# Attention work queues: when the next head group's preparation starts, when pending follow-up work is flushed, and how the interleaving budget is split

A Trainium2 kernel in Tile, reviewed for correctness before it was run.

## The reference

~~~python
import numpy as np
import jax
import jax.numpy as jnp
def _softmax(x, axis=-1):
    return jax.nn.softmax(x, axis=axis)
def _gelu(x):
    return jax.nn.gelu(x, approximate=True)
def _silu(x):
    return jax.nn.silu(x)
def _sigmoid(x):
    return jax.nn.sigmoid(x)
def _layernorm(x, axis=-1, eps=1e-05):
    m = jnp.mean(x, axis=axis, keepdims=True)
    v = jnp.var(x, axis=axis, keepdims=True)
    return (x - m) / jnp.sqrt(v + eps)
def _scatter_add(tgt, idx, src, axis=0):
    return tgt.at[idx].add(src)
def _segment_sum(src, seg, n):
    return jax.ops.segment_sum(src, seg, n)
kernel_name = 'mk_macaron_d1_jaxref_r4_b155b3'
def setup_inputs(seed: int=0):
    np.random.seed(seed)
    _w = jnp.asarray
    def _L0_attn_setup():
        import jax, jax.numpy as jnp
        import numpy as np
        E = 256
        H = 16
        D = E // H
        K = 4
        MAX_SEQ = 2048
        ROPE_BASE = 10000.0
        SCALE = D ** (-0.5)
        def rotate_half(x):
            half = x.shape[-1] // 2
            return jnp.concatenate([-x[..., half:], x[..., :half]], axis=-1)
        def _rope_cache():
            inv_freq = 1.0 / ROPE_BASE ** (jnp.arange(0, D, 2, dtype=jnp.float32) / D)
            t = jnp.arange(MAX_SEQ, dtype=jnp.float32)
            freqs = jnp.outer(t, inv_freq)
            emb = jnp.concatenate([freqs, freqs], axis=-1)
            return (jnp.cos(emb), jnp.sin(emb))
        key = jax.random.key(seed)
        ks = jax.random.split(key, 6)
        B, S = (2, 512)
        w_scale = E ** (-0.5)
        return {'x': jax.random.normal(ks[0], (B, S, E), dtype=jnp.float32), 'Wq': jax.random.normal(ks[1], (E, E), dtype=jnp.float32) * w_scale, 'Wk': jax.random.normal(ks[2], (E, E), dtype=jnp.float32) * w_scale, 'Wv': jax.random.normal(ks[3], (E, E), dtype=jnp.float32) * w_scale, 'Wr': jax.random.normal(ks[4], (E, H * K), dtype=jnp.float32) * w_scale, 'Wo': jax.random.normal(ks[5], (E, E), dtype=jnp.float32) * w_scale}
    _L0_attn_in = _L0_attn_setup()
    def _L0_ffn_setup():
        import math
        import jax, jax.numpy as jnp
        import numpy as np
        D_MODEL = 256
        NUM_EXPERTS = 8
        D_FF_EXPERT = max(64, int(D_MODEL * 4 * 0.25))
        THRESHOLD = 0.9
        CAP_FACTOR = 1.0
        INIT_STD = 0.02
        def _xmoe_route(probs):
            N, E = probs.shape
            order = jnp.argsort(-probs, axis=-1)
            p_sorted = jnp.take_along_axis(probs, order, axis=-1)
            csum = jnp.cumsum(p_sorted, axis=-1)
            reached = (csum >= THRESHOLD).at[:, -1].set(True)
            k_idx = jnp.argmax(reached, axis=-1)
            select_prefix = jnp.arange(E)[None, :] <= k_idx[:, None]
            rows = jnp.arange(N)[:, None]
            assign_mask = jnp.zeros((N, E), dtype=bool).at[rows, order].set(select_prefix)
            rank = jnp.arange(1, E + 1, dtype=probs.dtype)[None, :]
            R_sorted = jnp.where(select_prefix, p_sorted - rank, jnp.full_like(p_sorted, -1000000000.0))
            R = jnp.zeros((N, E), dtype=probs.dtype).at[rows, order].set(R_sorted)
            capacity = int(math.ceil(N / E) * CAP_FACTOR)
            C = min(capacity, N)
            tok_order = jnp.argsort(-R, axis=0)
            topC = tok_order[:C, :]
            keep = jnp.zeros((N, E), dtype=bool).at[topC, jnp.arange(E)[None, :]].set(True)
            final_mask = assign_mask & keep
            return jnp.where(final_mask, probs, jnp.zeros_like(probs))
        key = jax.random.key(seed)
        k_x, k_g, k_w1, k_w2 = jax.random.split(key, 4)
        B, T = (4, 512)
        x = jax.random.normal(k_x, (B, T, D_MODEL), dtype=jnp.float32)
        bound = 1.0 / math.sqrt(D_MODEL)
        gate_w = jax.random.uniform(k_g, (NUM_EXPERTS, D_MODEL), minval=-bound, maxval=bound, dtype=jnp.float32)
        w1 = INIT_STD * jax.random.normal(k_w1, (NUM_EXPERTS, D_FF_EXPERT, D_MODEL), dtype=jnp.float32)
        w2 = INIT_STD * jax.random.normal(k_w2, (NUM_EXPERTS, D_MODEL, D_FF_EXPERT), dtype=jnp.float32)
        return {'x': x, 'gate_w': gate_w, 'w1': w1, 'w2': w2}
    _L0_ffn_in = _L0_ffn_setup()
    _d = {'L0_attn_x': _L0_attn_in['x'], 'L0_attn_Wq': _L0_attn_in['Wq'], 'L0_attn_Wk': _L0_attn_in['Wk'], 'L0_attn_Wv': _L0_attn_in['Wv'], 'L0_attn_Wr': _L0_attn_in['Wr'], 'L0_attn_Wo': _L0_attn_in['Wo'], 'L0_ffn_gate_w': _L0_ffn_in['gate_w'], 'L0_ffn_w1': _L0_ffn_in['w1'], 'L0_ffn_w2': _L0_ffn_in['w2']}
    _x0 = _d['L0_attn_x']
    _d['L0_attn_x'] = jax.random.normal(jax.random.fold_in(jax.random.key(seed), 1), (4, 2048, 256), dtype=_x0.dtype)
    del _x0
    return _d
def reference(L0_attn_x, L0_attn_Wq, L0_attn_Wk, L0_attn_Wv, L0_attn_Wr, L0_attn_Wo, L0_ffn_gate_w, L0_ffn_w1, L0_ffn_w2):
    def _L0_attn_ref(x, Wq, Wk, Wv, Wr, Wo):
        import jax, jax.numpy as jnp
        import numpy as np
        E = 256
        H = 16
        D = E // H
        K = 4
        MAX_SEQ = 2048
        ROPE_BASE = 10000.0
        SCALE = D ** (-0.5)
        def rotate_half(x):
            half = x.shape[-1] // 2
            return jnp.concatenate([-x[..., half:], x[..., :half]], axis=-1)
        def _rope_cache():
            inv_freq = 1.0 / ROPE_BASE ** (jnp.arange(0, D, 2, dtype=jnp.float32) / D)
            t = jnp.arange(MAX_SEQ, dtype=jnp.float32)
            freqs = jnp.outer(t, inv_freq)
            emb = jnp.concatenate([freqs, freqs], axis=-1)
            return (jnp.cos(emb), jnp.sin(emb))
        B, S, _ = x.shape
        q = (x @ Wq).reshape(B, S, H, D).transpose(0, 2, 1, 3)
        k = (x @ Wk).reshape(B, S, H, D).transpose(0, 2, 1, 3)
        v = (x @ Wv).reshape(B, S, H, D).transpose(0, 2, 1, 3)
        logits = (x @ Wr).reshape(B, S, H, K).transpose(0, 2, 1, 3)
        node_probs = jax.nn.softmax(logits, axis=-1)
        expected_pos = jnp.cumsum(node_probs, axis=2) - node_probs
        cos_c, sin_c = _rope_cache()
        pos = jnp.clip(expected_pos, 0.0, MAX_SEQ - 1)
        pf = pos.astype(jnp.int32)
        pc = jnp.minimum(pf + 1, MAX_SEQ - 1)
        frac = (pos - pf.astype(pos.dtype))[..., None]
        cos = cos_c[pf] + frac * (cos_c[pc] - cos_c[pf])
        sin = sin_c[pf] + frac * (sin_c[pc] - sin_c[pf])
        cos_w = jnp.einsum('bhsk,bhskd->bhsd', node_probs, cos)
        sin_w = jnp.einsum('bhsk,bhskd->bhsd', node_probs, sin)
        q_r = q * cos_w + rotate_half(q) * sin_w
        k_r = k * cos_w + rotate_half(k) * sin_w
        node_w = jnp.einsum('bhik,bhjk->bhij', node_probs, node_probs)
        scores = jnp.einsum('bhid,bhjd->bhij', q_r, k_r) * SCALE
        scores = scores + jnp.log(node_w + 1e-08)
        causal = jnp.tril(jnp.ones((S, S), dtype=bool))
        scores = jnp.where(causal[None, None], scores, -jnp.inf)
        attn = jax.nn.softmax(scores, axis=-1)
        out = jnp.einsum('bhij,bhjd->bhid', attn, v)
        out = out.transpose(0, 2, 1, 3).reshape(B, S, E)
        return out @ Wo
    def _L0_ffn_ref(x, gate_w, w1, w2):
        import math
        import jax, jax.numpy as jnp
        import numpy as np
        D_MODEL = 256
        NUM_EXPERTS = 8
        D_FF_EXPERT = max(64, int(D_MODEL * 4 * 0.25))
        THRESHOLD = 0.9
        CAP_FACTOR = 1.0
        INIT_STD = 0.02
        def _xmoe_route(probs):
            N, E = probs.shape
            order = jnp.argsort(-probs, axis=-1)
            p_sorted = jnp.take_along_axis(probs, order, axis=-1)
            csum = jnp.cumsum(p_sorted, axis=-1)
            reached = (csum >= THRESHOLD).at[:, -1].set(True)
            k_idx = jnp.argmax(reached, axis=-1)
            select_prefix = jnp.arange(E)[None, :] <= k_idx[:, None]
            rows = jnp.arange(N)[:, None]
            assign_mask = jnp.zeros((N, E), dtype=bool).at[rows, order].set(select_prefix)
            rank = jnp.arange(1, E + 1, dtype=probs.dtype)[None, :]
            R_sorted = jnp.where(select_prefix, p_sorted - rank, jnp.full_like(p_sorted, -1000000000.0))
            R = jnp.zeros((N, E), dtype=probs.dtype).at[rows, order].set(R_sorted)
            capacity = int(math.ceil(N / E) * CAP_FACTOR)
            C = min(capacity, N)
            tok_order = jnp.argsort(-R, axis=0)
            topC = tok_order[:C, :]
            keep = jnp.zeros((N, E), dtype=bool).at[topC, jnp.arange(E)[None, :]].set(True)
            final_mask = assign_mask & keep
            return jnp.where(final_mask, probs, jnp.zeros_like(probs))
        B, T, D = x.shape
        N = B * T
        xf = x.reshape(N, D)
        probs = jax.nn.softmax(xf @ gate_w.T, axis=-1)
        scores_sel = _xmoe_route(probs)
        h = jax.nn.gelu(jnp.einsum('nd,efd->enf', xf, w1), approximate=False)
        y_e = jnp.einsum('enf,edf->end', h, w2)
        y = jnp.einsum('ne,end->nd', scores_sel, y_e)
        return y.reshape(B, T, D)
    x = L0_attn_x
    x = x + 0.5 * _L0_ffn_ref(_layernorm(x, axis=-1), L0_ffn_gate_w, L0_ffn_w1, L0_ffn_w2)
    x = x + _L0_attn_ref(_layernorm(x, axis=-1), L0_attn_Wq, L0_attn_Wk, L0_attn_Wv, L0_attn_Wr, L0_attn_Wo)
    x = x + 0.5 * _L0_ffn_ref(_layernorm(x, axis=-1), L0_ffn_gate_w, L0_ffn_w1, L0_ffn_w2)
    return x
_drawn_inputs = setup_inputs
def setup_inputs(seed=0):
    import zlib
    import numpy as np
    out = dict(_drawn_inputs(seed))
    spreads = {}
    factors = {'L0_ffn_gate_w': 4.147, 'L0_ffn_w1': 3.983, 'L0_ffn_w2': 3.862}
    for name, (base, spread) in spreads.items():
        noise = np.random.default_rng([zlib.crc32(name.encode()), seed]).standard_normal(out[name].shape)
        drawn = base * np.exp(spread * noise) if base else spread * noise
        out[name] = jnp.asarray(drawn.astype(out[name].dtype))
    for name, factor in factors.items():
        out[name] = (out[name] * factor).astype(out[name].dtype)
    return out
~~~

## The kernel before

This version deadlocked:

~~~text
DeadlockException: Deadlock detected!
Tile xs_o_11911 (needed by I-11912, InstDMACopy from kernel.py::681) is waiting for a slot of tag 'xs_o' (without tag= or offset=, a tile's tag is its name) of pool 'att' (bufs=1); all of that tag's slots are held by xs_o_11504.
Tile xn_11282 (needed by I-11283, InstTensorScalarPtr from kernel.py::354) is waiting for a slot of tag 'xn' (without tag= or offset=, a tile's tag is its name) of pool 'att' (bufs=2); all of that tag's slots are held by xn_11220, xn_11239.
Tile xs_11352 (needed by I-11353, InstDMACopy from kernel.py::324) is waiting for a slot of tag 'xs' (without tag= or offset=, a tile's tag is its name) of pool 'att' (bufs=2); all of that tag's slots are held by xs_11218, xs_11280.
Tile node_6860 (needed by I-6869, InstTensorCopy from kernel.py::389) is waiting for a slot of tag 'node' (without tag= or offset=, a tile's tag is its name) of pool 'att' (bufs=2); all of that tag's slots are held by node_4303, node_4694.
Tile sc_7005 (needed by I-7006, InstMatmult from kernel.py::552) is waiting for a slot of tag 'ring' of pool 'ps_rg' (bufs=5); all of that tag's slots are held by ps_a_6862, ps_a_6902, ps_a_6935, ps_a_6968, ps_a_6997.
If the tiles on a line above must be live at the same time, raise bufs= for their tag or give some of them another tag.
  line 823, in kernel: build(nc, B, S, arrays)
  line 799, in build: with tile.TileContext(nc) as tc:
~~~

~~~python
import math
from contextlib import ExitStack
import numpy as np
import concourse.bass as bass
import concourse.tile as tile
from concourse import mybir
from concourse._compat import with_exitstack
F32 = mybir.dt.float32
AF = mybir.ActivationFunctionType
ALU = mybir.AluOpType
AX = mybir.AxisListType
PSUM = bass.MemoryType.PSUM
DRAM = bass.MemoryType.DRAM
P = 128
E = 256
H, D, K = 16, 16, 4
HG = 4
NG = H // HG
NF = D // 2
NX, FF = 8, 256
THRESHOLD = 0.9
EPS = 1e-5
MAX_POS = 2047.0
GW = 3 * HG * D + HG * K
NEG = -3.0e38
ROUND = 8388608.0
TWO_PI_HI = 6.28125
TWO_PI_LO = 2.0 * math.pi - TWO_PI_HI
PI_DOWN = 3.1415925
C_ID, C_TRI, C_BLK, C_CAUSAL, C_ROPE, C_END = 0, 128, 256, 384, 512, 512 + 3 * NF
def constants():
    c = np.zeros((P, C_END), np.float32)
    r = np.arange(P)
    c[:, C_ID:C_TRI] = np.eye(P)
    c[:, C_TRI:C_BLK] = r[:, None] < r[None, :]
    c[:, C_BLK:C_CAUSAL] = r[:, None] % NX == r[None, :] % NX
    c[:, C_CAUSAL:C_ROPE] = np.where(r[None, :] <= r[:, None], 0.0, NEG)
    inv = (1.0 / 10000.0 ** (np.arange(0, D, 2, dtype=np.float64) / D)).astype(np.float32)
    c[:, C_ROPE : C_ROPE + NF] = inv
    c[:, C_ROPE + NF : C_ROPE + 2 * NF] = np.cos(inv.astype(np.float64)) - 1.0
    c[:, C_ROPE + 2 * NF :] = np.sin(inv.astype(np.float64))
    return c
@with_exitstack
def macaron_kernel(
    ctx: ExitStack,
    tc: tile.TileContext,
    x: bass.AP,
    w_att: bass.AP,
    w_o: bass.AP,
    w_gate: bass.AP,
    w_1: bass.AP,
    w_2: bass.AP,
    consts: bass.AP,
    out: bass.AP,
    B: int,
):
    nc = tc.nc
    N = x.shape[0]
    S = N // B
    NT = N // P
    TB = S // P
    NI = S // 512
    TPR = NT // 16
    CAP = math.ceil(N / NX)
    cpool = ctx.enter_context(tc.tile_pool(name="const", bufs=1))
    dpool = ctx.enter_context(tc.tile_pool(name="dram", bufs=1, space=DRAM))
    cst = cpool.tile([P, C_END], F32, name="cst")
    nc.sync.dma_start(out=cst, in_=consts)
    ident = cst[:, C_ID:C_TRI]
    tri = cst[:, C_TRI:C_BLK]
    blk = cst[:, C_BLK:C_CAUSAL]
    causal = cst[:, C_CAUSAL:C_ROPE]
    inv_f = cst[:, C_ROPE : C_ROPE + NF]
    cos_1 = cst[:, C_ROPE + NF : C_ROPE + 2 * NF]
    sin_1 = cst[:, C_ROPE + 2 * NF : C_END]
    ones = cpool.tile([P, P], F32, name="ones")
    nc.vector.memset(ones, 1.0)
    eps = cpool.tile([P, 1], F32, name="eps")
    nc.vector.memset(eps, EPS)
    half_pi = cpool.tile([P, 1], F32, name="half_pi")
    nc.vector.memset(half_pi, math.pi / 2)
    x_1 = [dpool.tile([S, E], F32, name=f"x_1_{b}") for b in range(B)]
    x_2 = [dpool.tile([S, E], F32, name=f"x_2_{b}") for b in range(B)]
    def rows(ap, t, n):
        return ap[t * P : (t + n) * P, :].rearrange("(t p) d -> p t d", p=P)
    def bcast(ap, shape):
        return ap.to_broadcast(shape)
    def norm_transposed(pool, psum, src, n, dst):
        stats = pool.tile([P, n, 6], F32, name="stats", tag="stats")
        mv = pool.tile([P, n, 2], F32, name="mv", tag="mv")
        for i in range(n):
            nc.vector.bn_stats(out=stats[:, i, :], in_=src[:, i, :])
            nc.vector.bn_aggr(out=mv[:, i, :], in_=stats[:, i, :])
        rstd = pool.tile([P, n], F32, name="rstd", tag="rstd")
        nc.scalar.activation(rstd, mv[:, :, 1], AF.Sqrt, bias=eps)
        nc.vector.reciprocal(rstd, rstd)
        for i in range(0, n, 2):
            xn = pool.tile([P, 2, E], F32, name="xn", tag="xn", bufs=2)
            ps = psum.tile([P, 2, 2 * P], F32, name="ps_t", tag="misc")
            for j in range(2):
                nc.vector.tensor_scalar(
                    xn[:, j, :], src[:, i + j, :], mv[:, i + j, 0:1], rstd[:, i + j : i + j + 1],
                    ALU.subtract, ALU.mult,
                )
                for c in range(2):
                    nc.tensor.transpose(
                        ps[:, c, j * P : (j + 1) * P], xn[:, j, c * P : (c + 1) * P], ident
                    )
            nc.scalar.copy(dst[:, :, i * P : (i + 2) * P], ps)
            yield
    def exclusive_scan(pool, src, n, w, tag):
        a = pool.tile([P, n, w], F32, name="scan", tag=tag, bufs=2)
        nc.vector.memset(a[:, 0:1, :], 0.0)
        nc.vector.tensor_copy(a[:, 1:n, :], src[:, 0 : n - 1, :])
        s = 1
        while s < n:
            nxt = pool.tile([P, n, w], F32, name="scan", tag=tag, bufs=2)
            nc.vector.tensor_copy(nxt[:, 0:s, :], a[:, 0:s, :])
            nc.vector.tensor_tensor(nxt[:, s:n, :], a[:, s:n, :], a[:, 0 : n - s, :], ALU.add)
            a = nxt
            s *= 2
        return a
    def route(pool, psum, logits, score):
        full = [P, NT, NX]
        prob = pool.tile(full, F32, name="prob")
        col = pool.tile([P, NT], F32, name="col")
        nc.vector.tensor_reduce(col, logits, AX.X, ALU.max)
        nc.vector.tensor_tensor(prob, logits, bcast(col.unsqueeze(2), full), ALU.subtract)
        nc.scalar.activation(prob, prob, AF.Exp)
        nc.vector.tensor_reduce(col, prob, AX.X, ALU.add)
        nc.vector.reciprocal(col, col)
        nc.vector.tensor_tensor(prob, prob, bcast(col.unsqueeze(2), full), ALU.mult)
        rank = pool.tile(full, F32, name="rank")
        before = pool.tile(full, F32, name="before")
        CH = min(16, NT)
        for c in range(0, NT, CH):
            pc = prob[:, c : c + CH, :]
            ahead = pool.tile([P, CH, NX, NX], F32, name="ahead", tag="ahead")
            for e in range(NX):
                nc.vector.tensor_tensor(
                    ahead[:, :, 0 : e + 1, e], bcast(pc[:, :, e : e + 1], [P, CH, e + 1]),
                    pc[:, :, 0 : e + 1], ALU.is_gt,
                )
                if e + 1 < NX:
                    nc.vector.tensor_tensor(
                        ahead[:, :, e + 1 : NX, e], bcast(pc[:, :, e : e + 1], [P, CH, NX - e - 1]),
                        pc[:, :, e + 1 : NX], ALU.is_ge,
                    )
            nc.vector.tensor_reduce(rank[:, c : c + CH, :], ahead, AX.X, ALU.add)
            nc.gpsimd.tensor_tensor(
                ahead, ahead, bcast(pc.unsqueeze(2), [P, CH, NX, NX]), ALU.mult
            )
            nc.vector.tensor_reduce(before[:, c : c + CH, :], ahead, AX.X, ALU.add)
        sel = pool.tile(full, F32, name="sel")
        nc.vector.tensor_scalar(sel, before, THRESHOLD, None, ALU.is_lt)
        nc.vector.tensor_scalar(rank, rank, 1.0, None, ALU.add)
        nc.vector.tensor_tensor(rank, prob, rank, ALU.subtract)
        nc.vector.tensor_tensor(rank, rank, sel, ALU.mult)
        nc.vector.tensor_scalar(sel, sel, 1.0, 1e9, ALU.subtract, ALU.mult)
        by_row = pool.tile([P, TPR, 16, NX], F32, name="by_row")
        nc.vector.tensor_tensor(
            by_row.rearrange("p g r e -> p r g e"), rank.rearrange("p (r g) e -> p r g e", g=TPR),
            sel.rearrange("p (r g) e -> p r g e", g=TPR), ALU.add,
        )
        ranked = pool.tile([P, TPR * P], F32, name="ranked")
        ps = psum.tile([P, 512], F32, name="ps_r", tag="misc")
        for g in range(TPR):
            nc.tensor.transpose(
                ps[:, g * P : (g + 1) * P], by_row[:, g].rearrange("p r e -> p (r e)"), ident
            )
        nc.vector.tensor_copy(ranked, ps[:, 0 : TPR * P])
        least = pool.tile([P, 1], F32, name="least", tag="least", bufs=2)
        nc.vector.memset(least, -8.0)
        mask = pool.tile([P, TPR * P], F32, name="mask")
        for i in range(28):
            step = 8.0 * 2.0**-i
            tried = pool.tile([P, 1], F32, name="tried", tag="tried", bufs=2)
            nc.vector.tensor_scalar(tried, least, step, None, ALU.add)
            count = pool.tile([P, 1], F32, name="count", tag="count", bufs=2)
            nc.vector.tensor_scalar(mask, ranked, tried, None, ALU.is_ge, ALU.add, accum_out=count)
            ps = psum.tile([P, 512], F32, name="ps_c", tag="misc")
            nc.tensor.matmul(ps[:, 0:1], lhsT=blk, rhs=count, start=True, stop=True)
            rise = pool.tile([P, 1], F32, name="rise", tag="rise", bufs=2)
            nc.vector.tensor_scalar(rise, ps[:, 0:1], CAP - 0.5, step, ALU.is_ge, ALU.mult)
            nxt = pool.tile([P, 1], F32, name="least", tag="least", bufs=2)
            nc.vector.tensor_tensor(nxt, least, rise, ALU.add)
            least = nxt
        above = pool.tile(full, F32, name="above")
        equal = pool.tile(full, F32, name="equal")
        count = pool.tile([P, 1], F32, name="count", tag="count", bufs=2)
        for op, dst in ((ALU.is_gt, above), (ALU.is_ge, equal)):
            if op == ALU.is_gt:
                nc.vector.tensor_scalar(mask, ranked, least, None, op, ALU.add, accum_out=count)
            else:
                nc.vector.tensor_scalar(mask, ranked, least, None, op)
            ps = psum.tile([P, TPR, P], F32, name="ps_m", tag="misc")
            for g in range(TPR):
                nc.tensor.transpose(ps[:, g, :], mask[:, g * P : (g + 1) * P], ident)
            nc.vector.tensor_copy(
                dst.rearrange("p (r g) e -> p g r e", g=TPR),
                ps.rearrange("p g (r e) -> p g r e", e=NX),
            )
        nc.vector.tensor_tensor(equal, equal, above, ALU.subtract)
        ps = psum.tile([P, 512], F32, name="ps_c", tag="misc")
        nc.tensor.matmul(ps[:, 0:1], lhsT=blk, rhs=count, start=True, stop=True)
        room = pool.tile([P, 1], F32, name="room")
        nc.vector.tensor_scalar(room, ps[:, 0:1], -1.0, float(CAP), ALU.mult, ALU.add)
        room_e = pool.tile([P, NX], F32, name="room_e")
        nc.vector.tensor_scalar(room_e, ident[:, 0:NX], room, None, ALU.mult)
        ps = psum.tile([P, 512], F32, name="ps_c", tag="misc")
        nc.tensor.matmul(ps[:, 0:NX], lhsT=ones, rhs=room_e, start=True, stop=True)
        nc.vector.tensor_copy(room_e, ps[:, 0:NX])
        ps = psum.tile([P, NT, NX], F32, name="ps_s", tag="misc")
        nc.tensor.matmul(ps, lhsT=ones, rhs=equal, start=True, stop=True)
        earlier = exclusive_scan(pool, ps, NT, NX, "scan_e")
        ps = psum.tile([P, NT, NX], F32, name="ps_s", tag="misc")
        nc.tensor.matmul(ps, lhsT=tri, rhs=equal, start=True, stop=True)
        nc.vector.tensor_tensor(earlier, ps, earlier, ALU.add)
        nc.vector.tensor_tensor(earlier, earlier, bcast(room_e.unsqueeze(1), full), ALU.is_lt)
        nc.vector.tensor_tensor(equal, equal, earlier, ALU.mult)
        nc.vector.tensor_tensor(above, above, equal, ALU.add)
        nc.vector.scalar_tensor_tensor(score, prob, 0.5, above, ALU.mult, ALU.mult)
    def experts(source, sink):
        with tc.tile_pool(name="ffn", bufs=1) as pool, tc.tile_pool(
            name="ffn_misc", bufs=2, space=PSUM
        ) as psum:
            w1 = pool.tile([P, 2, NX * FF], F32, name="w1")
            w2 = pool.tile([P, 2, NX, E], F32, name="w2")
            wg = pool.tile([P, 2, NX], F32, name="wg")
            xs = pool.tile([P, NT, E], F32, name="xs")
            xnT = pool.tile([P, 2, N], F32, name="xnT")
            score = pool.tile([P, NT, NX], F32, name="score")
            nc.scalar.dma_start(out=wg, in_=w_gate.rearrange("(c p) e -> p c e", p=P))
            for t in range(0, NT, 4):
                nc.sync.dma_start(out=xs[:, t : t + 4, :], in_=source(t, 4))
            nc.scalar.dma_start(out=w1, in_=w_1.rearrange("(c p) f -> p c f", p=P))
            nc.scalar.dma_start(out=w2, in_=w_2.rearrange("(c p) e d -> p c e d", p=P))
            with tc.tile_pool(name="route", bufs=1) as rpool, tc.tile_pool(
                name="route_ps", bufs=1, space=PSUM
            ) as rpsum:
                logits = rpsum.tile([P, NT, NX], F32, name="logits")
                for t in range(0, NT, 4):
                    for _ in norm_transposed(
                        rpool, psum, xs[:, t : t + 4, :], 4, xnT[:, :, t * P : (t + 4) * P]
                    ):
                        pass
                    for i in range(t, t + 4):
                        for c in range(2):
                            nc.tensor.matmul(
                                logits[:, i, :], lhsT=xnT[:, c, i * P : (i + 1) * P],
                                rhs=wg[:, c, :], start=c == 0, stop=c == 1,
                            )
                route(rpool, psum, logits, score)
            with tc.tile_pool(name="hid", bufs=3) as hpool, tc.tile_pool(
                name="hid_ps", bufs=3, space=PSUM
            ) as hpsum:
                def hidden(t, e):
                    hT = hpool.tile([P, 2, 512], F32, name="hT")
                    for f in range(2):
                        ph = hpsum.tile([P, 512], F32, name="ph")
                        at = e * FF + f * P
                        for c in range(2):
                            nc.tensor.matmul(
                                ph, lhsT=w1[:, c, at : at + P],
                                rhs=xnT[:, c, t * P : t * P + 512], start=c == 0, stop=c == 1,
                            )
                        nc.scalar.activation(hT[:, f, :], ph, AF.Gelu)
                    return hT
                def output(t, e, hT):
                    for i in range(0, 4, 2):
                        po = hpsum.tile([P, 2, E], F32, name="po")
                        for j in range(2):
                            at = (i + j) * P
                            for f in range(2):
                                nc.tensor.matmul(
                                    po[:, j, :], lhsT=hT[:, f, at : at + P], rhs=w2[:, f, e, :],
                                    start=f == 0, stop=f == 1,
                                )
                        for j in range(2):
                            at = t + i + j
                            nc.vector.scalar_tensor_tensor(
                                xs[:, at, :], po[:, j, :], score[:, at, e : e + 1], xs[:, at, :],
                                ALU.mult, ALU.add,
                            )
                    if e == NX - 1:
                        nc.sync.dma_start(out=sink(t, 4), in_=xs[:, t : t + 4, :])
                units = [(t, e) for t in range(0, NT, 4) for e in range(NX)]
                last = None
                for t, e in units:
                    hT = hidden(t, e)
                    if last is not None:
                        output(*last)
                    last = (t, e, hT)
                output(*last)
    def attention():
        pool = actx.enter_context(tc.tile_pool(name="att", bufs=1))
        ps_rg = actx.enter_context(tc.tile_pool(name="ps_rg", bufs=5, space=PSUM))
        ps_ac = actx.enter_context(tc.tile_pool(name="ps_ac", bufs=1, space=PSUM))
        wa = pool.tile([P, 2, NG, GW], F32, name="wa")
        wo = pool.tile([P, 2, E], F32, name="wo")
        nc.scalar.dma_start(out=wa, in_=w_att.rearrange("(c p) g w -> p c g w", p=P))
        nc.scalar.dma_start(out=wo, in_=w_o.rearrange("(c p) d -> p c d", p=P))
        slot_q = pool.tile([P, 4, HG, 32], F32, name="slot_q")
        slot_k = pool.tile([P, 4, HG, 32], F32, name="slot_k")
        slot_m = pool.tile([P, 4, HG, 32], F32, name="slot_m")
        for s in (slot_q, slot_k, slot_m):
            nc.gpsimd.memset(s, 0.0)
        nc.gpsimd.memset(slot_k[:, :, :, 0:1], 1.0)
        acc = [ps_ac.tile([P, 512], F32, name=f"acc_{p}") for p in range(2)]
        den = ps_ac.tile([P, 512], F32, name="den")
        nc.vector.memset(den, 0.0)
        seqs = {}
        outs = {}
        def bank(name):
            return ps_rg.tile([P, 512], F32, name=name, tag="ring")
        def layer_norm(b):
            xnT = pool.tile([P, 2, S], F32, name="xnT", tag="xnT")
            seqs[b] = xnT
            stats = pool.tile([P, TB, 6], F32, name="stats", tag="stats")
            mv = pool.tile([P, TB, 2], F32, name="mv", tag="mv")
            rstd = pool.tile([P, TB], F32, name="rstd", tag="rstd")
            def read(t):
                xs = pool.tile([P, 4, E], F32, name="xs", tag="xs", bufs=2)
                nc.sync.dma_start(out=xs, in_=rows(x_1[b], t, 4))
                return xs
            nxt = read(0)
            yield
            yield
            for t in range(TB):
                if t % 4 == 0:
                    xs, nxt = nxt, read((t + 4) % TB)
                nc.vector.bn_stats(out=stats[:, t, :], in_=xs[:, t % 4, :])
                nc.vector.bn_aggr(out=mv[:, t, :], in_=stats[:, t, :])
                if t % 2:
                    yield
            nc.scalar.activation(rstd, mv[:, :, 1], AF.Sqrt, bias=eps)
            nc.vector.reciprocal(rstd, rstd)
            yield
            made = []
            def turn():
                t, xn = made.pop(0)
                ps = bank("ps_t").rearrange("p (c n) -> p c n", c=2)
                for j in range(2):
                    for c in range(2):
                        nc.tensor.transpose(
                            ps[:, c, j * P : (j + 1) * P], xn[:, j, c * P : (c + 1) * P], ident
                        )
                nc.scalar.copy(xnT[:, :, t * P : (t + 2) * P], ps)
            for t in range(0, TB, 2):
                if t % 4 == 0:
                    xs, nxt = nxt, read(t + 4) if t + 4 < TB else None
                xn = pool.tile([P, 2, E], F32, name="xn", tag="xn", bufs=2)
                for j in range(2):
                    nc.vector.tensor_scalar(
                        xn[:, j, :], xs[:, t % 4 + j, :], mv[:, t + j, 0:1],
                        rstd[:, t + j : t + j + 1], ALU.subtract, ALU.mult,
                    )
                made.append((t, xn))
                yield
                if len(made) > 1:
                    turn()
            yield
            turn()
            yield
        def prepare(b, g, u):
            if g == 0:
                yield from layer_norm(b)
            xnT = seqs[b]
            w = HG * D
            qk = pool.tile([P, 2, TB, w], F32, name="qk", tag="qk")
            v = pool.tile([P, TB, HG, D], F32, name="v", tag="v")
            node = pool.tile([P, TB, HG, K], F32, name="node", tag="node", bufs=2)
            share = pool.tile([P, TB, HG, K], F32, name="share", tag="share", bufs=2)
            for t in range(0, TB, 2):
                ps = bank("ps_a").rearrange("p (t w) -> p t w", t=2)
                for j in range(2):
                    for c in range(2):
                        nc.tensor.matmul(
                            ps[:, j, 0:GW], lhsT=xnT[:, c, (t + j) * P : (t + j + 1) * P],
                            rhs=wa[:, c, g, :], start=c == 0, stop=c == 1,
                        )
                nc.scalar.copy(
                    qk[:, :, t : t + 2, :].rearrange("p s t w -> p t s w"),
                    ps[:, :, 0 : 2 * w].rearrange("p t (s w) -> p t s w", s=2),
                )
                nc.scalar.copy(
                    v[:, t : t + 2].rearrange("p t h d -> p t (h d)"), ps[:, :, 2 * w : 3 * w]
                )
                nc.scalar.copy(
                    node[:, t : t + 2].rearrange("p t h k -> p t (h k)"), ps[:, :, 3 * w : GW]
                )
                yield
            n3 = node.rearrange("p t h k -> p (t h) k")
            s3 = [P, TB * HG, K]
            one = pool.tile([P, TB * HG], F32, name="one", tag="one")
            nc.vector.tensor_reduce(one, n3, AX.X, ALU.max)
            nc.vector.tensor_tensor(n3, n3, bcast(one.unsqueeze(2), s3), ALU.subtract)
            nc.scalar.activation(n3, n3, AF.Exp)
            yield
            nc.vector.tensor_reduce(one, n3, AX.X, ALU.add)
            nc.vector.reciprocal(one, one)
            nc.vector.tensor_tensor(n3, n3, bcast(one.unsqueeze(2), s3), ALU.mult)
            yield
            nc.gpsimd.tensor_scalar(share, node, 1e-8, 1.0, ALU.add, ALU.mult)
            flat = node.rearrange("p t h k -> p t (h k)")
            ps = bank("ps_n")[:, 0 : 2 * TB * HG * K].rearrange("p (s t w) -> p s t w", s=2, t=TB)
            nc.tensor.matmul(ps[:, 0], lhsT=ones, rhs=flat, start=True, stop=True)
            nc.tensor.matmul(ps[:, 1], lhsT=tri, rhs=flat, start=True, stop=True)
            pos = exclusive_scan(pool, ps[:, 0], TB, HG * K, "scan_p")
            nc.vector.tensor_tensor(pos, ps[:, 1], pos, ALU.add)
            yield
            nc.vector.tensor_scalar(pos, pos, 0.0, MAX_POS, ALU.max, ALU.min)
            base = pool.tile([P, TB, HG * K], F32, name="base", tag="base")
            over = pool.tile([P, TB, HG * K], F32, name="over", tag="over")
            nc.vector.tensor_scalar(base, pos, ROUND, None, ALU.add)
            nc.vector.tensor_scalar(base, base, ROUND, None, ALU.subtract)
            nc.vector.tensor_tensor(over, base, pos, ALU.is_gt)
            nc.vector.tensor_tensor(base, base, over, ALU.subtract)
            nc.vector.tensor_tensor(over, pos, base, ALU.subtract)
            nc.vector.tensor_tensor(over, over, flat, ALU.mult)
            yield
            n1 = 8 * HG * K
            n2 = 8 * HG
            wide = [P, n1, NF]
            thin = [P, n2, NF]
            both = [P, n2, 2, NF]
            cos_b = bcast(cos_1.unsqueeze(1), thin)
            sin_b = bcast(sin_1.unsqueeze(1), thin)
            angles = []
            for half in range(0, TB, 8):
                tr = slice(half, half + 8)
                base_h = base[:, tr, :].rearrange("p t c -> p (t c)").unsqueeze(2)
                ang = pool.tile(wide, F32, name="ang", tag="ang", bufs=2)
                turn = pool.tile(wide, F32, name="turn", tag="turn", bufs=2)
                nc.vector.tensor_tensor(
                    ang, bcast(base_h, wide), bcast(inv_f.unsqueeze(1), wide), ALU.mult
                )
                yield
                nc.vector.tensor_scalar(turn, ang, 0.5 / math.pi, ROUND, ALU.mult, ALU.add)
                nc.vector.tensor_scalar(turn, turn, ROUND, None, ALU.subtract)
                yield
                nc.vector.scalar_tensor_tensor(ang, turn, -TWO_PI_HI, ang, ALU.mult, ALU.add)
                yield
                nc.vector.scalar_tensor_tensor(ang, turn, -TWO_PI_LO, ang, ALU.mult, ALU.add)
                yield
                nc.gpsimd.tensor_scalar(ang, ang, PI_DOWN, -PI_DOWN, ALU.min, ALU.max)
                angles.append((ang, turn))
            yield
            trigs = []
            for ang, turn in angles:
                nc.scalar.activation(turn, ang, AF.Abs)
                nc.scalar.activation(ang, ang, AF.Sin)
                nc.scalar.activation(turn, turn, AF.Sin, bias=half_pi, scale=-1.0)
                trigs.append((turn, ang))
            yield
            def turned_by(s, half, cw, sw, eng):
                tr = slice(half, half + 8)
                z = qk[:, s, tr, :].rearrange("p t (h a f) -> p (t h) a f", a=2, f=NF)
                turned = pool.tile(both, F32, name="turned", tag=f"turned{s}")
                eng.tensor_tensor(turned[:, :, 0, :], z[:, :, 1, :], sw[:, :, 0, :], ALU.mult)
                eng.tensor_tensor(turned[:, :, 1, :], z[:, :, 0, :], sw[:, :, 1, :], ALU.mult)
                yield
                eng.tensor_tensor(z, z, cw, ALU.mult)
                yield
                eng.tensor_tensor(z, z, turned, ALU.add)
                yield
            for half, (cs, sn) in zip(range(0, TB, 8), trigs):
                tr = slice(half, half + 8)
                node_h = flat[:, tr, :].rearrange("p t c -> p (t c)").unsqueeze(2)
                over_h = over[:, tr, :].rearrange("p t c -> p (t c)").unsqueeze(2)
                sums = []
                for trig in (cs, sn):
                    for weight in (node_h, over_h):
                        prod = pool.tile(wide, F32, name="prod", tag="prod", bufs=2)
                        by = nc.gpsimd if weight is node_h else nc.vector
                        by.tensor_tensor(prod, trig, bcast(weight, wide), ALU.mult)
                        yield
                        four = prod.rearrange("p (h k) f -> p h (k f)", k=K)
                        nc.gpsimd.tensor_tensor(
                            four[:, :, 0 : 2 * NF], four[:, :, 0 : 2 * NF],
                            four[:, :, 2 * NF : 4 * NF], ALU.add,
                        )
                        got = pool.tile(thin, F32, name="got", tag=f"got{len(sums)}")
                        nc.gpsimd.tensor_tensor(
                            got, four[:, :, 0:NF], four[:, :, NF : 2 * NF], ALU.add
                        )
                        sums.append(got)
                        yield
                c_p, c_f, s_p, s_f = sums
                cw = pool.tile(both, F32, name="cw", tag="cw")
                sw = pool.tile(both, F32, name="sw", tag="sw")
                prod = pool.tile(wide, F32, name="prod", tag="prod", bufs=2)
                a, d, e, f = (prod[:, i * n2 : (i + 1) * n2, :] for i in range(4))
                nc.gpsimd.tensor_tensor(a, c_f, cos_b, ALU.mult)
                nc.gpsimd.tensor_tensor(d, s_f, sin_b, ALU.mult)
                nc.vector.tensor_tensor(e, s_f, cos_b, ALU.mult)
                nc.vector.tensor_tensor(f, c_f, sin_b, ALU.mult)
                yield
                nc.gpsimd.tensor_tensor(a, a, d, ALU.subtract)
                nc.gpsimd.tensor_tensor(cw[:, :, 0, :], a, c_p, ALU.add)
                nc.vector.tensor_tensor(e, e, f, ALU.add)
                nc.vector.tensor_tensor(sw[:, :, 1, :], e, s_p, ALU.add)
                yield
                nc.gpsimd.tensor_copy(cw[:, :, 1, :], cw[:, :, 0, :])
                nc.vector.tensor_scalar(sw[:, :, 0, :], sw[:, :, 1, :], -1.0, None, ALU.mult)
                yield
                for _ in zip(turned_by(0, half, cw, sw, nc.vector),
                             turned_by(1, half, cw, sw, nc.gpsimd)):
                    yield
                for t in range(half, half + 8, 4):
                    for s, slot, tag in ((0, slot_q, "qT"), (1, slot_k, "kT")):
                        nc.gpsimd.tensor_copy(
                            slot[:, :, :, 1 : D + 1].rearrange("p t h d -> p (t h) d"),
                            qk[:, s, t : t + 4, :].rearrange("p t (h d) -> p (t h) d", d=D),
                        )
                        yield
                        yield
                        ps = bank("ps_t")
                        for i in range(4):
                            nc.tensor.transpose(
                                ps[:, i * P : (i + 1) * P],
                                slot[:, i].rearrange("p h w -> p (h w)"), ident,
                            )
                        dst = pool.tile([P, 512], F32, name=tag, tag=tag, bufs=8 if s else 7)
                        nc.scalar.copy(dst, ps)
                        u[tag].append(dst)
                        yield
            u["v"], u["share"], u["node"] = v, share, node
            yield from weighted(u, 0)
            u["ready"] = True
        def weighted(u, t):
            vn = pool.tile([P, 4, HG, K * D], F32, name="vn", tag="vn", bufs=5)
            shape = [P, 4 * HG, K, D]
            nc.gpsimd.tensor_tensor(
                vn.rearrange("p t h (k d) -> p (t h) k d", k=K),
                bcast(u["v"][:, t : t + 4].rearrange("p t h d -> p (t h) d").unsqueeze(2), shape),
                bcast(
                    u["share"][:, t : t + 4].rearrange("p t h k -> p (t h) k").unsqueeze(3), shape
                ),
                ALU.mult,
            )
            u["vn"].append(vn)
            yield
        def scores(u, ib, jt, pair):
            off = max(0, jt - 4 * ib) * P
            q, k = u["qT"][ib], u["kT"][jt // 4]
            js = slice((jt % 4) * P, (jt % 4 + 1) * P)
            out = []
            for j in range(2):
                r = slice(32 * (2 * pair + j), 32 * (2 * pair + j) + D + 1)
                sc = bank("sc")
                nc.tensor.matmul(
                    sc[:, off:512], lhsT=k[r, js], rhs=q[r, off:512], start=True, stop=True
                )
                out.append(sc)
            return off, out
        def weights(made, u, ib, jt, pair):
            off, tiles = made
            for j in range(2):
                ex = pool.tile([P, 512], F32, name="ex", tag="ex", bufs=8)
                nc.scalar.activation(
                    ex[:, off:512], tiles[j][:, off:512], AF.Exp, scale=D**-0.5
                )
                if jt >= 4 * ib:
                    diag = ex[:, off : off + P]
                    nc.gpsimd.affine_select(
                        out=diag, in_=diag, pattern=[[1, P]], compare_op=ALU.is_ge,
                        fill=0.0, base=0, channel_multiplier=-1,
                    )
                u["ex"][2 * pair + j] = ex
        def summed(u, ib, jt, pair, ex):
            off = max(0, jt - 4 * ib) * P
            for j in range(2):
                nc.tensor.matmul(
                    acc[pair][64 * j : 64 * j + 64, off:512], lhsT=u["vn"][jt // 4][:, jt % 4, 2 * pair + j, :],
                    rhs=ex[2 * pair + j][:, off:512], start=jt == 0, stop=jt == 4 * ib + 3,
                )
        def summed_weights(u, ib, jt, ex):
            off = max(0, jt - 4 * ib) * P
            for h in range(HG):
                nc.tensor.matmul(
                    den[32 * h : 32 * h + K, off:512], lhsT=u["share"][:, jt, h, :],
                    rhs=ex[h][:, off:512], start=jt == 0, stop=jt == 4 * ib + 3,
                )
        def maximum(u, ib, i, c, pair):
            n = 512 if c < ib else (i + 1) * P
            q, k = u["qT"][ib], u["kT"][c]
            made = []
            for j in range(2):
                h = 2 * pair + j
                r = slice(32 * h, 32 * h + D + 1)
                sc = bank("mx")
                nc.tensor.matmul(
                    sc[:, 0:n], lhsT=q[r, i * P : (i + 1) * P], rhs=k[r, 0:n], start=True, stop=True
                )
                made.append(sc)
            for j in range(2):
                h, sc = 2 * pair + j, made[j]
                if c == ib:
                    diag = sc[:, n - P : n]
                    nc.vector.tensor_tensor(diag, diag, causal, ALU.add)
                nc.vector.tensor_reduce(
                    u["top"][ib][:, i, h, c : c + 1], sc[:, 0:n], AX.X, ALU.max
                )
        def negated(u, ib):
            nc.vector.tensor_reduce(
                slot_m[:, :, :, 0].rearrange("p t h -> p (t h)"),
                u["top"][ib][:, :, :, 0 : ib + 1].rearrange("p t h c -> p (t h) c"),
                AX.X, ALU.max, negate=True,
            )
            yield
            yield
            ps = bank("ps_t")
            for i in range(4):
                nc.tensor.transpose(
                    ps[:, i * P : (i + 1) * P], slot_m[:, i].rearrange("p h w -> p (h w)"), ident
                )
            q = u["qT"][ib]
            nc.vector.tensor_tensor(q, ps, q, ALU.add)
            u["asked"].add(ib)
            yield
        def normalise(u, ib):
            of = [pool.tile([P, 512], F32, name="oT", tag="oT", bufs=3) for _ in range(3)]
            nc.scalar.copy(of[0], acc[0])
            nc.vector.tensor_copy(of[1], acc[1])
            nc.scalar.copy(of[2], den)
            yield
            yield
            nq = u["node"][:, 4 * ib : 4 * ib + 4]
            part = []
            for n, t in ((2, of[2]), (0, of[0]), (1, of[1])):
                ps = bank("ps_o")
                for i in range(4):
                    nc.tensor.transpose(
                        ps[:, i * P : (i + 1) * P], t[:, i * P : (i + 1) * P], ident
                    )
                if n == 2:
                    tot = pool.tile([P, 4 * HG, K], F32, name="tot", tag="tot")
                    nc.vector.tensor_tensor(
                        tot, ps.rearrange("p (t w) -> p t w", w=32)[:, :, 0:K],
                        nq.rearrange("p t h k -> p (t h) k"), ALU.mult,
                    )
                    rec = pool.tile([P, 4 * HG], F32, name="rec", tag="rec", bufs=2)
                    nc.vector.tensor_reduce(rec, tot, AX.X, ALU.add)
                    nc.vector.reciprocal(rec, rec)
                    yield
                    continue
                by_node = pool.tile([P, 4, 2 * K, D], F32, name="by_node", tag="by_node")
                nc.vector.tensor_tensor(
                    by_node, ps.rearrange("p (t k d) -> p t k d", t=4, d=D),
                    bcast(
                        nq[:, :, 2 * n : 2 * n + 2, :].rearrange("p t h k -> p t (h k)").unsqueeze(3),
                        [P, 4, 2 * K, D],
                    ),
                    ALU.mult,
                )
                yield
                four = by_node.rearrange("p t (h k) d -> p (t h) (k d)", k=K)
                nc.gpsimd.tensor_tensor(
                    four[:, :, 0 : 2 * D], four[:, :, 0 : 2 * D], four[:, :, 2 * D : 4 * D], ALU.add
                )
                one = pool.tile([P, 8, D], F32, name="sum_n", tag="sum_n", bufs=2)
                nc.gpsimd.tensor_tensor(one, four[:, :, 0:D], four[:, :, D : 2 * D], ALU.add)
                yield
                at = u["g"] * HG * D + n * 2 * D
                nc.gpsimd.tensor_tensor(
                    outs[u["b"], ib][:, :, at : at + 2 * D].rearrange(
                        "p t (h d) -> p t h d", d=D
                    ),
                    one.rearrange("p (t h) d -> p t h d", h=2),
                    bcast(
                        rec.rearrange("p (t h) -> p t h", h=HG)[:, :, 2 * n : 2 * n + 2].unsqueeze(3),
                        [P, 4, 2, D],
                    ),
                    ALU.mult,
                )
                yield
        def project(b, ib):
            o = outs.pop((b, ib))
            xs = pool.tile([P, 4, E], F32, name="xs_o", tag="xs_o")
            nc.sync.dma_start(out=xs, in_=rows(x_1[b], 4 * ib, 4))
            for t in range(0, 4, 2):
                ps = bank("ps_p").rearrange("p (t c n) -> p t c n", t=2, c=2)
                for j in range(2):
                    for c in range(2):
                        nc.tensor.transpose(
                            ps[:, j, c, :], o[:, t + j, c * P : (c + 1) * P], ident
                        )
                oc = pool.tile([P, 2, 2, P], F32, name="oc", tag="oc", bufs=2)
                nc.scalar.copy(oc, ps)
                yield
                ps = bank("ps_w").rearrange("p (t e) -> p t e", t=2)
                for j in range(2):
                    for c in range(2):
                        nc.tensor.matmul(
                            ps[:, j, :], lhsT=oc[:, j, c, :], rhs=wo[:, c, :],
                            start=c == 0, stop=c == 1,
                        )
                nc.vector.tensor_tensor(xs[:, t : t + 2, :], ps, xs[:, t : t + 2, :], ALU.add)
                yield
            nc.sync.dma_start(out=rows(x_2[b], 4 * ib, 4), in_=xs)
        def unit(b, g):
            return {"b": b, "g": g, "qT": [], "kT": [], "ex": {}, "asked": set(), "top": {},
                    "vn": [], "ready": False}
        units = [unit(b, g) for b in range(B) for g in range(NG)]
        steps = [(u, ib, jt) for u in units for ib in range(NI) for jt in range(4 * ib + 4)]
        left = {
            pair: [
                (u, ib, i, c) for u in units for ib in range(NI) for i in range(4)
                for c in range(ib + 1)
            ]
            for pair in range(2)
        }
        to_do = {}
        for pair in range(2):
            for u, ib, i, c in left[pair]:
                to_do[id(u), ib] = to_do.get((id(u), ib), 0) + 1
        urgent, behind = [], []
        def advance(queue):
            while queue:
                try:
                    next(queue[0])
                    return True
                except StopIteration:
                    queue.pop(0)
            return False
        def take(pair):
            if not left[pair]:
                return
            u, ib, i, c = left[pair][0]
            if not u["ready"]:
                return
            left[pair].pop(0)
            if ib not in u["top"]:
                u["top"][ib] = pool.tile([P, 4, HG, NI], F32, name="top", tag="top", bufs=4)
            maximum(u, ib, i, c, pair)
            to_do[id(u), ib] -= 1
            if not to_do[id(u), ib]:
                urgent.append(negated(u, ib))
        def ask(u, ib):
            while ib not in u["asked"]:
                if to_do[id(u), ib]:
                    for pair in range(2):
                        if left[pair] and left[pair][0][:2] == (u, ib):
                            take(pair)
                else:
                    advance(urgent)
        for _ in prepare(units[0]["b"], units[0]["g"], units[0]):
            pass
        begun = 1
        ask(units[0], 0)
        for n, (u, ib, jt) in enumerate(steps):
            if ib == 0 and jt == 0:
                for t in range(4, TB, 4):
                    urgent.append(weighted(u, t))
                if begun < len(units):
                    w = units[begun]
                    behind.append(prepare(w["b"], w["g"], w))
                    begun += 1
            if n == 0:
                for pair in range(2):
                    weights(scores(u, ib, jt, pair), u, ib, jt, pair)
            ex = dict(u["ex"])
            nxt = steps[n + 1] if n + 1 < len(steps) else None
            if nxt is not None and nxt[2] == 0:
                while not nxt[0]["ready"]:
                    advance(behind)
                ask(nxt[0], nxt[1])
            for pair in range(2):
                if nxt is not None:
                    made = scores(*nxt, pair)
                take(1 - pair)
                if nxt is not None:
                    weights(made, *nxt, pair)
                summed(u, ib, jt, pair, ex)
                if pair == 1:
                    summed_weights(u, ib, jt, ex)
                    if jt == 4 * ib + 3:
                        if u["g"] == 0:
                            outs[u["b"], ib] = pool.tile([P, 4, E], F32, name="o", tag="o", bufs=5)
                        urgent.append(normalise(u, ib))
                        if u["g"] == NG - 1:
                            urgent.append(project(u["b"], ib))
                if not advance(urgent):
                    advance(behind)
                advance(behind)
        while advance(urgent) or advance(behind):
            pass
    experts(lambda t, n: rows(x, t, n), lambda t, n: rows(x_1[t // TB], t % TB, n))
    with ExitStack() as actx:
        attention()
    experts(lambda t, n: rows(x_2[t // TB], t % TB, n), lambda t, n: rows(out, t, n))
def build(nc, B, S, arrays):
    args = [
        nc.dram_tensor(n, a.shape, mybir.dt.from_np(a.dtype), kind="ExternalInput").ap()
        for n, a in arrays.items()
    ]
    args.append(nc.dram_tensor("out", (B * S, E), F32, kind="ExternalOutput").ap())
    with tile.TileContext(nc) as tc:
        macaron_kernel(tc, *args, B)
def layouts(L0_attn_x, L0_attn_Wq, L0_attn_Wk, L0_attn_Wv, L0_attn_Wr, L0_attn_Wo,
            L0_ffn_gate_w, L0_ffn_w1, L0_ffn_w2):
    a = np.ascontiguousarray
    x = np.asarray(L0_attn_x)
    groups = [
        np.asarray(w).reshape(E, NG, -1) for w in (L0_attn_Wq, L0_attn_Wk, L0_attn_Wv, L0_attn_Wr)
    ]
    return {
        "x": a(x.reshape(-1, E)),
        "w_att": a(np.concatenate(groups, axis=2)),
        "w_o": a(L0_attn_Wo),
        "w_gate": a(np.asarray(L0_ffn_gate_w).T),
        "w_1": a(np.asarray(L0_ffn_w1).transpose(2, 0, 1).reshape(E, NX * FF)),
        "w_2": a(np.asarray(L0_ffn_w2).transpose(2, 0, 1)),
        "consts": constants(),
    }
def kernel(**inputs):
    import concourse.bacc as bacc
    from concourse.bass_utils import run_bass_kernel_spmd
    B, S, _ = inputs["L0_attn_x"].shape
    arrays = layouts(**inputs)
    nc = bacc.Bacc("TRN2", target_bir_lowering=False, num_devices=1)
    build(nc, B, S, arrays)
    r = run_bass_kernel_spmd(nc, [arrays], core_ids=[0])
    return r.results[0]["out"].reshape(B, S, E)
~~~

## The change

The attention phase interleaves the main score/accumulate steps with two generator queues: `urgent` (weighted values, maxima, normalisation, projection) and `behind` (preparation of the next head group). The change starts each preparation at the second query block instead of the first. Before that it flushes all pending urgent work, so that the older group's `node` and `v` tiles are finished with when their slots are needed again. Each half-step then spends two advances, urgent work first and preparation with what is left.

~~~diff
--- before.py
+++ after.py
@@ -747,13 +747,18 @@
                     advance(urgent)
         for _ in prepare(units[0]["b"], units[0]["g"], units[0]):
             pass
         begun = 1
+        older = False
         ask(units[0], 0)
         for n, (u, ib, jt) in enumerate(steps):
             if ib == 0 and jt == 0:
                 for t in range(4, TB, 4):
                     urgent.append(weighted(u, t))
+            if ib == min(1, NI - 1) and jt == 0:
+                while older and advance(urgent):
+                    pass
+                older = True
                 if begun < len(units):
                     w = units[begun]
                     behind.append(prepare(w["b"], w["g"], w))
                     begun += 1
@@ -780,11 +785,11 @@
                             outs[u["b"], ib] = pool.tile([P, 4, E], F32, name="o", tag="o", bufs=5)
                         urgent.append(normalise(u, ib))
                         if u["g"] == NG - 1:
                             urgent.append(project(u["b"], ib))
-                if not advance(urgent):
-                    advance(behind)
-                advance(behind)
+                for _ in range(2):
+                    if not advance(urgent):
+                        advance(behind)
         while advance(urgent) or advance(behind):
             pass
     experts(lambda t, n: rows(x, t, n), lambda t, n: rows(x_1[t // TB], t % TB, n))
     with ExitStack() as actx:
~~~

## The check

The check is the build for the chip, then a run in the instruction-level simulator with its race detector on. The run must end, and the outputs must be finite and agree with the reference within bounds. The ways it can end:

A. it passes
B. a data race: two accesses to the same memory (SBUF, PSUM or DRAM) that nothing orders, a PSUM bank conflict among them
C. a semaphore race: a wait that different increments can meet, or an increment or clear that is not ordered with a wait and can change what the wait sees
D. deadlock or hang: instructions wait on each other for ever, whether the build finds the cycle, the simulator stops, or the run times out
E. NaN or inf turns up in an output or on the way
F. wrong values: finite, but they differ from the reference by more than the check allows
G. a read of memory that was never written or still holds another tile's data, or an access out of bounds
H. the build refuses the kernel: no space, an operand or instruction that the hardware rules do not allow, or a check of the builder such as low-precision accumulation
I. the chip stops the program with an error

## The review, before the run

Sizes: B=4, S=2048, TB=16, NI=4, 16 units of 40 steps (4, 8, 12 and 16 per `ib`).

**Slots (the old deadlock).** If every tag's tile n+bufs is first written, in code order, after the last access of tile n, the earliest unscheduled instruction can always proceed. Tag by tag:
- `node` (2): preparation of unit U+1 needs the slot of U-1, whose last reader is `normalise(U-1, 3)`. It is now issued at the latest by `while older and advance(urgent)` at (U,1,0), before `behind.append(prepare(...))`. Unit 0 skips the flush, but unit 1 takes the free second slot.
- `v` (1): the readers `weighted(u, 4..12)` are flushed at (U,1,0) at the latest. In unit 0 the queue holds only the end of `negated` and these three, so they finish in step 0.
- `qT` (7): the fourth tile of U+1 needs q0 of U, last used by `scores(U,0,*)`, which is issued before (U,1,0).
- `kT` (8), `share` (2), `vn` (5), `top` (4), `ex` (8) and `o` (5) are consistent. `xnT` and `qk` are used only inside preparations, which run one after another.
- `ring` (5): no ring tile lives across a `yield`. The peak is two `sc` plus two `mx`, so 4.
- `oT`, `rec`, `by_node`, `xs_o` and `oc`: `urgent` is FIFO, so these generators never overlap.
- `xs` and `xn` in `layer_norm`: the double buffering holds through the wrap `read((t + 4) % TB)`.

**Termination.** `while not nxt[0]["ready"]` always has a preparation in `behind`, pushed 35 steps earlier.

**`acc` and `den` (least trust).** They are single tiles, overwritten by `start=jt == 0`. The first stage of `normalise` must therefore be issued before the next block's `summed`. It is pushed in pair 1 of a block's last step and gets only two advances there.
- ib 0→1: the flush at (u,1,0) precedes `summed`. Unit 0 has an empty queue after `ask`.
- ib 1→2 and 2→3: at most 23 of 24 and 36 of 40 maxima are done on the slower list, so `ask` forces the rest and drains the queue down to a finished `negated`. The copies come first.
- ib 3→next unit: `prepare` has 75 yields (96 with `layer_norm`), so the 76th call sets `ready`. Behind-calls: 28 by step 10, 30 after step 11, 31 after step 13, 67 after step 22, 69 after step 23, 70 after step 25, 74 after step 26, 76 in pair 0 of step 27. `take(0)` starts in step 27 and `take(1)` in step 28. The twelfth `take(1)` lands in pair 0 of step 39 and pushes `negated(u+1,1)`. Two of its three stages run there. In pair 1 the third stage runs, then the second advance pops it and issues the `normalise` copies. It is in time by one advance.
- Unit 0 becomes ready at step 29, with 10 and 11 maxima by the end, so the queue is empty. Before a g=0 unit, 97 calls end at step 34. The `negated` pushed in step 38 is finished by `ask` in step 39, so the copies are again first. The pattern repeats for every b.

**PSUM.** 5+2+1 banks. The `acc` halves use quadrants 0–1 and 2–3, and `den` uses one quadrant per head, so the `start` flags clear disjoint zero regions (the Trainium skill, "PSUM — Partial Sum Buffer"). At jt=0 `off` is 0, so all 512 columns are started. The unused rows of `den` are zeroed once.

**Uninitialised reads.** The slot tiles are zeroed. `sc`, `mx` and `ex` are read only over the columns written. `top` is read over `0 : ib + 1`. `vn[1..3]` exist before (u,1,4).

**Numerics.** Factoring `node_w + 1e-8` through `share` is exact because the probabilities sum to one. The max is folded in through row 0 of q and k. Sine arguments are clamped to ±π. Future scores are finite before `affine_select` zeroes them. The routing code is untouched.

**Space.** Tile shapes and `bufs` are unchanged. The attention pool is about 204 KiB by my sum, under 208 with the constants.

Chances: A 0.83, B 0.02, C 0.01, D 0.06, E 0.01, F 0.04, G 0.01, H 0.01, I 0.01.
Forecast: A

## The result

The version passed the check. It also gave the right result on a Trainium2 chip.

## Why

**What the earlier run shows.** In the old code, `behind.append(prepare(...))` ran at `ib == 0 and jt == 0`. Each half-step then made at most one urgent advance and tried at least one `behind` advance.

`normalise(U-1, 3)` enters `urgent` in the last half-step of unit U-1 and needs seven advances to reach its last use of `nq`. Where it does not begin with `layer_norm` (as for the third unit, whose `node` waits here), `prepare(U+1)` writes `node` on its first advance, in the first half-step of unit U. In code order, then, the copy into the third `node` tile comes first and the last readers of the first tile come later.

With `bufs=2` that copy waits for a slot whose release lies behind it. The message says the same: `node_6860` waits and two older `node` tiles hold. The `ps_a` banks cannot be freed, because each still needs its copy into that `node` tile, and five of them fill the `ring`. `sc_7005` comes after them in code and waits. Any `ps_o` still to come for `normalise` is a later `ring` tile, so it cannot be written either. The cycle is closed. The `xn`, `xs` and `xs_o` lines carry higher tile numbers and read as consequences.

**Why `node` holds now.** Two guards put the readers first. `while older and advance(urgent)` empties the queue just before `prepare` is pushed. In addition, `if not advance(urgent): advance(behind)` lets preparation move only when `urgent` is empty. Either guard, by reading, places `normalise(U-1, 3)` before the `node` copy of `prepare(U+1)`. The forced `advance(behind)` before a new unit would bypass the second guard, but by the counts preparation is already finished there. Unit 0 needs no flush, since unit 1 takes the free second slot.

**`v`.** It has one slot, and its readers `weighted(u, 4..12)` are queued at step 0 of the unit. The same two guards (in unit 0 the second alone) finish them before the next `v` is written.

**`acc` and `den`.** These are single tiles overwritten by `start=jt == 0`. Tile orders accesses as traced, so copies traced late would come after the next block's start matmul, without a race.
- Block 0 to 1: the flush precedes `summed`. Unit 0 skips the flush, but `ask` has already drained its queue.
- Blocks 1 to 2 and 2 to 3: `ask` must force the last maxima, and it drains the queue down to a spent `negated`.
- Block 3 to the next unit: in the steady case `negated(u+1, 1)` is pushed in pair 0 of step 39. It takes two advances there and one in pair 1. The second advance of pair 1 pops it and issues the copies of `normalise`. One further `yield` in `negated` would move those copies behind the next unit's first `summed` (not run).

**PSUM groups.** Open groups share the banks `acc[p]` and `den`, but sit in separate quadrants (`64 * j`, `32 * h`). On trn2 a starting matmul clears bits per bank and quadrant (the Trainium skill, "PSUM — Partial Sum Buffer"), so they do not disturb each other. Outputs at a 16-partition pitch would put two groups in one quadrant, where groups are not independent (not run).

**Not settled.** The later push, the flush and the new split were run only together, so which of them is needed is unknown. Only B=4, S=2048 is shown. The counts above depend on NI=4 and on the number of yields, and other lengths are not run.

## On a chip

The shipped fits of the activation tables for Exp, Sin and Gelu have only bounded accuracy (the Trainium skill, "ScalarE: Activation LUTs"). Here the result reports a right answer on a Trainium2 chip for these inputs; speed and other inputs rest on nothing shown.

## The review in hindsight

The forecast was right. The deciding step was to compare, tag by tag, the last reader of a tile with the first writer that needs its slot, in code order: "preparation of unit U+1 needs the slot of U-1, whose last reader is `normalise(U-1, 3)`". The second was the count of advances for `acc` and `den`, ending in "It is in time by one advance". A recount of the 75 yields and of the `behind` calls per step gives the same figures.

There is one slip and one omission. "Unit 0 becomes ready at step 29" should name unit 1, which is prepared during unit 0. The `node` entry credits the flush alone, although the line `if not advance(urgent)` now also keeps preparation behind all pending urgent work. Seeing that would have made the `node` and `v` entries firmer and shown that the two guards overlap.

## What to carry to other kernels

When generators are interleaved at trace time, check that a tile's last reader is traced before the write that needs the slot again; if it is traced later, the build depends on whether the scheduler can still bring that reader forward. Compare the two queues by counting advances, tag by tag. After changing the interleaving, also recount every single-buffered accumulator. A copy traced after the next start matmul would be ordered faithfully behind it, when the old sums are already overwritten.
